# A change to a kernel

A Trainium2 kernel in raw Bass for eight cores. Each change is traced through the code before it is run; then its result is given, and at the end why.

## The inputs

From the reference program:

~~~python
kernel_name = 'mk_prb_d1_jaxref_1024_6d8bc7'
~~~

The reference program's inputs, by name, type and shape, before any split over the cores:

~~~text
L0_attn_x: float32 [8, 4096, 1024]
L0_attn_Wq: float32 [1024, 1024]
L0_attn_Wk: float32 [1024, 1024]
L0_attn_Wv: float32 [1024, 1024]
L0_attn_Wf: float32 [1024, 256]
L0_attn_g_norm_w: float32 [256]
L0_attn_Wo: float32 [1024, 1024]
L0_ffn_W_r: float32 [1024, 1024]
L0_ffn_W_k: float32 [1024, 1024]
L0_ffn_W_v: float32 [1024, 1024]
L0_ffn_mu_r: float32 [1024]
L0_ffn_mu_k: float32 [1024]
~~~

## The kernel

This version passes the check below. Parts that the changes do not touch are left out, as marked.

~~~python
import contextlib
import numpy as np
import ml_dtypes
import concourse.bass as bass
import concourse.mybir as mybir
from concourse.bass_utils import run_bass_kernel_spmd
F32 = mybir.dt.float32
BF16 = mybir.dt.bfloat16
AF = mybir.ActivationFunctionType
ALU = mybir.AluOpType
# ... lines 11 to 21 stand in the diff
    "v_pt",
    "v_PtT",
# ... lines 24 to 33 left out
    "v_Sp",
# ... lines 35 to 60 stand in the diff
            order += [(kind, 4 * s + g) for g in range(4)]
        order += [("v", 4 * s), ("v", 4 * s + 1), ("v", 4 * s + 2), ("kf", 4 * s)]
# ... lines 63 to 66 left out
    for kind in ("q", "k", "v", "kf"):
        order += [(kind, 4 * s + g) for g in range(4)]
    order += [("wo", p + g) for g in range(4)]
    for kind in ("r", "vf"):
# ... lines 71 to 75 left out
    def wait_ge(self, sem, value):
        if value > self.seen.get(sem, 0):
            self.seen[sem] = value
            self.engine.wait_ge(sem, value)
def build_program(T=4096):
    nc = bass.Bass("TRN2", target_bir_lowering=False, dynamic_dma_scratch_size=4096)
    NCH = T // 128
    NS = T // 256
    x_d = nc.dram_tensor("x", [T, 1024], F32, kind="ExternalInput").ap()
    w_d = {nm: nc.dram_tensor(nm, [1024, 1024], F32, kind="ExternalInput").ap()
           for nm in ("wq", "wk", "wv", "wo", "wrt", "wkt", "wvt")}
    w_d["wf"] = nc.dram_tensor("wf", [1024, 256], F32, kind="ExternalInput").ap()
# ... lines 88 to 90 left out
    identb_d = nc.dram_tensor("identb", [128, 128], BF16, kind="ExternalInput").ap()
# ... lines 92 to 96 left out
    with es:
# ... lines 98 to 101 left out
        w_sb = {nm: sb(nm + "_sb", [128, 8192], BF16)
                for nm in ("wq", "wk", "wv", "wo", "wrt", "wkt", "wvt")}
        w_sb["wf"] = sb("wf_sb", [128, 2048], BF16)
        identb = sb("identb_sb", [128, 128], BF16)
# ... lines 106 to 113 left out
        xnT3 = [t[:].rearrange("p (i t) -> p i t", i=8) for t in xnT]
        xr = sb("xr", [128, 2048], BF16)
        xk = sb("xk", [128, 2048], BF16)
# ... lines 117 to 121 left out
        xb = [sb("xb0", [128, 1024], F32), sb("xb1", [128, 1024], F32)]
        F_sb = [sb("F0", [128, 1024], F32), sb("F1", [128, 1024], F32)]
        t_r = sb("t_r", [128, 2048], F32)
        krelu = [sb("krelu0", [128, 512], BF16), sb("krelu1", [128, 512], BF16)]
# ... lines 126 to 135 left out
        kT = sb("kT", [128, 2048], BF16)
# ... lines 137 to 146 left out
        o_bf = [sb("o_bf0", [128, 1024], BF16), sb("o_bf1", [128, 1024], BF16)]
        oT = [sb("oT0", [128, 1024], BF16), sb("oT1", [128, 1024], BF16)]
# ... lines 149 to 161 left out
        pA = ps("pA", [128, 512])
        pL = ps("pL", [128, 512])
        pO = [ps("pO0", [128, 512]), ps("pO1", [128, 512])]
        pT = ps("pT", [128, 1024], BF16)
        S = {n: es.enter_context(nc.semaphore(n)) for n in SEMS}
        blk = es.enter_context(nc.Block())
        ORDER = dense_order(NS)
        PLACE = {kg: n for n, kg in enumerate(ORDER)}
# ... lines 170 to 175 stand in the diff
            return k_buf[:, a:a + n] if s else oT[a // 1024][:, a % 1024:a % 1024 + n]
        def r_cols(s, g):
            return t_r[:, g * 512:g * 512 + 512] if s else xb[g // 2][:, g % 2 * 512:g % 2 * 512 + 512]
# ... lines 179 to 185 stand in the diff
            else:
# ... lines 187 to 192 left out
            return v_sb if s else xn_bf
# ... lines 194 to 202 stand in the diff
        def _(e):
# ... lines 204 to 211 stand in the diff
                e.dma_start(out=x_of(c), in_=x_d[c * 128:(c + 1) * 128, :]).then_inc(
                    S["d_y%d" % j if s == 1 else "d_x%d" % j], 16)
            def last_gates(s):
                w.wait_ge(S["s_lam"], s + 1)
# ... lines 216 to 224 left out
            def store(c):
                w.wait_ge(S["v_wo"], 2 * c + 2)
                e.dma_start(out=out_d[c * 128:(c + 1) * 128, :], in_=F_of(c)[:]).then_inc(
                    S["d_out%d" % (c % 2)], 16)
# ... lines 229 to 236 stand in the diff
            def out_by_feature(c):
# ... lines 238 to 245 stand in the diff
            load_x(1)
            e.dma_start(out=identb[:], in_=identb_d).then_inc(S["d_id"], 16)
            for csrc, cdst in [(mur_d, mur), (muk_d, muk), (mask4_d, mask4),
                               (utri_d, utri), (gnw_d.partition_broadcast(128), gn)]:
                e.dma_start(out=cdst[:], in_=csrc).then_inc(S["d_const"], 16)
            load_x(2)
            load_x(3)
            def keys_by_token(s):
                w.wait_ge(S["s_k"], 4 * s + 4)
                w.wait_ge(S["t_hk"], 2 * s)
# ... lines 256 to 279 stand in the diff
            store(2 * NS - 1)
            w.wait_ge(S["d_out0"], 16 * NS)
            w.wait_ge(S["d_out1"], 16 * NS)
        @blk.gpsimd
        def _(e):
            w = Waits(e)
            def load_w(nm):
                e.dma_start(out=w_sb[nm][:].rearrange("p (i c) -> p i c", i=8),
                            in_=w_d[nm].rearrange("(i p) c -> p i c", p=128)).then_inc(S["d_" + nm], 16)
# ... lines 289 to 301 left out
            def square(s, g):
                n = 4 * s + g
                w.wait_ge(S["s_kf"], n + 1)
                w.wait_ge(S["t_vf"], 4 * s)
                w.wait_ge(S["t_r"], 8)
                e.tensor_tensor(out=kact[:, g * 512:(g + 1) * 512], in0=krelu[n % 2][:],
# ... lines 308 to 314 stand in the diff
                half = slice(h2 * 512, (h2 + 1) * 512)
                e.dma_start(out=w_sb[nm][:].rearrange("p (i c) -> p i c", i=8)[:, :, half],
                            in_=w_d[nm].rearrange("(i p) c -> p i c", p=128)[:, :, half]
                            ).then_inc(S["d_%s%d" % (nm, h2)], 16)
# ... lines 319 to 328 stand in the diff
            for s in range(NS):
                if 1 < s < NS - 1:
                    normalize(s + 1)
                for g in range(4):
                    square(s, g)
                if s == 1:
                    normalize(2)
                add_x(2 * s)
                add_x(2 * s + 1)
        @blk.tensor
        def _(e):
            w = Waits(e)
            def free_bank(kind, i):
                n = PLACE[kind, i]
                if n >= 3:
                    before, i3 = ORDER[n - 3]
                    w.wait_ge(S[EVAC[before]], COUNT[before, i3])
# ... lines 346 to 354 left out
            def by_token(kind, i, h2, wt, src, ready=None):
                free_bank(kind, i)
                bank = bank_of(kind, i)
                for d in range(8):
                    if ready is not None:
                        w.wait_ge(ready[0], ready[1] + d // 2 + 1)
                    m = e.matmul(out=bank[:], lhsT=src(d),
                                 rhs=wt[:, d * 1024 + h2 * 512:d * 1024 + h2 * 512 + 512],
                                 start=(d == 0), stop=(d == 7))
# ... lines 364 to 384 stand in the diff
            def kf(s, g):
                w.wait_ge(S["d_wkt"], 16)
# ... lines 387 to 400 stand in the diff
                w.wait_ge(S["d_wf"], 16)
                bank = pO[0] if s == 1 else pL
                if s != 1:
# ... lines 404 to 411 left out
            def decays(s):
                w.wait_ge(S["s_e"], s + 1)
                w.wait_ge(S["v_hilo"], s + 1)
                if s == 1:
                    w.wait_ge(S["v_lg"], 2)
                e.matmul(out=pL[:], lhsT=utri[:], rhs=l_hi[:], start=True, stop=False)
# ... lines 418 to 424 stand in the diff
                    w.wait_ge(S["v_am"], c)
# ... lines 426 to 429 left out
                                     rhs=q_cols(s, o, 128), start=(ii == 0), stop=(ii == 1))
# ... lines 431 to 437 stand in the diff
                                    identity=identb[:])
                m.then_inc(S["t_ST"], 1)
            def logits(c):
# ... lines 441 to 457 left out
# ... lines 458 to 468 stand in the diff
# ... lines 469 to 472 left out
                m.then_inc(S["t_hk"], 1)
# ... lines 474 to 479 left out
                m.then_inc(S["t_hv"], 1)
            def weights_by_slot(c):
                s, j = c // 2, c % 2
# ... lines 483 to 488 stand in the diff
                m.then_inc(S["t_PtT"], 1)
            def token_weights(c):
                s, j = c // 2, c % 2
                w.wait_ge(S["v_PtT"], 2 * c + 2)
# ... lines 493 to 502 left out
            def read_out(c):
# ... lines 504 to 511 left out
                for h in range(4):
# ... lines 513 to 518 left out
                    if h % 2 == 1:
                        m.then_inc(S["t_o"], 1)
# ... lines 521 to 539 stand in the diff
# ... lines 540 to 544 left out
# ... lines 545 to 612 stand in the diff
                updates(c0 - 1)
# ... lines 614 to 690 left out
            r(s, 3)
            for g in range(4):
                vf(s, g)
            for c in (c0, c1):
                wo(c, 0)
                wo(c, 1)
        @blk.vector
        def _(e):
            w = Waits(e)
# ... lines 700 to 705 left out
            def norm_stats(s):
# ... lines 707 to 716 left out
# ... lines 717 to 722 stand in the diff
                w.wait_ge(S["t_PtT"], c - 1)
                e.tensor_tensor(out=Pt[j][:], in0=sm_e[j], in1=lam[:, j * 256:(j + 1) * 256],
                                op=ALU.mult).then_inc(S["v_pt"], 1)
            def weights_by_slot(c):
                j = c % 2
                w.wait_ge(S["t_PtT"], c + 1)
# ... lines 729 to 734 left out
            def mask_b(c):
                w.wait_ge(S["t_B"], c + 1)
                w.wait_ge(S["t_o"], 2 * c)
                e.scalar_tensor_tensor(out=Bm[:], in0=pA[:], scalar=-1.0, in1=mask4[:],
                                       op0=ALU.mult, op1=ALU.mult).then_inc(S["v_bm"], 1)
# ... lines 740 to 749 left out
            def key_decay(c):
# ... lines 751 to 772 left out
            def value_state_bf(c):
# ... lines 774 to 777 left out
                for n in (0, 1):
                    half = slice(n * 256, (n + 1) * 256)
# ... lines 780 to 782 left out
            def weight_sums(c):
                j = c % 2
                w.wait_ge(S["s_sme"], c + 1)
                seq(e.reduce_sum(out=ssm[:, 4 * j:4 * j + 4],
                                 in_=sm_e[j].rearrange("p (h m) -> p h m", h=4), axis=AX))
                after()
                e.reciprocal(out=rs[:, 4 * j:4 * j + 4], in_=ssm[:, 4 * j:4 * j + 4]).then_inc(S["v_rs"], 1)
            def mean_squares(s, cols=slice(0, 8)):
                w.wait_ge(S["v_rs"], 2 * s + cols.stop // 4)
                seq(e.tensor_tensor(out=v2[:, cols], in0=rs[:, cols], in1=rs[:, cols], op=ALU.mult))
                after()
                w.wait_ge(S["s_ssq"], 8 * s + cols.stop)
                w.wait_ge(S["s_rms"], rms_before(s))
                e.tensor_tensor(out=v3[:, cols], in0=ssq[:, cols], in1=v2[:, cols], op=ALU.mult
                                ).then_inc(S["v_v3"], 1)
            def out_scale(s, cols=slice(0, 8)):
                w.wait_ge(S["s_rms"], rms_before(s) + 1 + cols.start // 4)
                w.wait_ge(S["v_osc"], 8 * s)
                seq(e.tensor_tensor(out=osc[:, cols], in0=rstd[:, cols], in1=rs[:, cols], op=ALU.mult))
                after()
            def normalize_out(c):
                j = c % 2
                for h in range(4):
                    hs = slice(h * 256, (h + 1) * 256)
                    e.scalar_tensor_tensor(out=o_bf[j][:, hs], in0=o_bf[j][:, hs],
# ... lines 808 to 814 stand in the diff
                w.wait_ge(S["s_ssq"], min(8 * s, 8))
# ... lines 816 to 819 left out
            def mix_r(s, tiles):
                w.wait_ge(S["t_r"], 4 * s)
                for i in tiles:
                    b = i * 256
                    m = e.scalar_tensor_tensor(out=xr[:, b:b + 256], in0=xk[:, b:b + 256],
                                               scalar=mur[:, i:i + 1], in1=xnT3[s % 2][:, i, 15:271],
# ... lines 826 to 832 stand in the diff
                    seq(e.tensor_tensor(out=o_bf[n][:].rearrange("p (i t) -> p i t", i=4),
# ... lines 834 to 836 left out
                for i in range(8):
                    b = i % 4 * 256
# ... lines 839 to 848 stand in the diff
# ... lines 849 to 870 left out
            def slots_by_slot(s):
                w.wait_ge(S["t_ST"], s + 1)
                w.wait_ge(S["t_B"], 2 * s)
                e.tensor_copy(out=ST[:], in_=pT[:, 0:512]).then_inc(S["v_ST"], 1)
            def logits(c):
# ... lines 876 to 878 left out
                w.wait_ge(S["s_lam"], s + 1)
# ... lines 880 to 883 left out
                e.reduce_max(out=negmax[:, j:j + 1], in_=sm_lg, axis=AX, negate=True
# ... lines 885 to 894 stand in the diff
                                       in1=bank_of("vf", n)[:], op0=ALU.add, op1=ALU.mult
                                       ).then_inc(S["v_vf"], 1)
            def add_attention(c, h2):
                j = c % 2
                f = F_of(c)[:, h2 * 512:(h2 + 1) * 512]
                w.wait_ge(S["t_wo"], 2 * c + h2 + 1)
# ... lines 901 to 912 stand in the diff
            seq(e.memset(xnT3[0][:, :, 15], 0.0))
# ... lines 914 to 920 stand in the diff
# ... lines 921 to 926 left out
# ... lines 927 to 985 stand in the diff
# ... lines 986 to 1065 left out
            out_scale(s, first)
# ... lines 1067 to 1075 stand in the diff
                add_attention(c, 0)
                add_attention(c, 1)
        @blk.scalar
        def _(e):
# ... lines 1080 to 1086 left out
            def norm_rstd(s):
# ... lines 1088 to 1093 left out
                e.activation(out=lnr[:], in_=lnr[:], func=AF.Exp, scale=-0.5).then_inc(S["s_rstd"], 1)
            def q(s, g):
                w.wait_ge(S["t_q"], COUNT["q", 4 * s + g])
                if s > 1:
                    w.wait_ge(S["t_lg"], 2 * s)
# ... lines 1099 to 1119 stand in the diff
                e.copy(out=v_of(s)[:, g * 512:(g + 1) * 512], in_=bank_of("v", 4 * s + g)[:]
                       ).then_inc(S["s_v"], 1)
            def kf(s, g):
                n = 4 * s + g
                w.wait_ge(S["t_kf"], n + 1)
# ... lines 1125 to 1132 stand in the diff
                    w.wait_ge(S["v_mixk"], 18)
# ... lines 1134 to 1143 left out
            def decays(s):
                w.wait_ge(S["t_d"], s + 1)
                w.wait_ge(S["v_pt"], 2 * s)
                w.wait_ge(S["d_row"], 16 * s)
                seq(e.activation(out=lam[:], in_=pL[:], func=AF.Exp))
                e.activation(out=linv[:], in_=pL[:], func=AF.Exp, scale=-1.0).then_inc(S["s_lam"], 1)
            def softmax_exp(c):
                j = c % 2
                w.wait_ge(S["v_max"], c + 1)
                w.wait_ge(S["v_pt"], c - 1)
                w.wait_ge(S["v_hilo"], 2)
                w.wait_ge(S["s_gate"], 2)
                e.activation(out=sm_e[j], in_=sm_lg, func=AF.Exp, bias=negmax[:, j:j + 1]
# ... lines 1157 to 1163 stand in the diff
                    w.wait_ge(S["t_o"], 2 * c + half + 1)
                    e.copy(out=o_bf[j][:, half * 512:(half + 1) * 512], in_=pO[half][:]
                           ).then_inc(S["s_ocp"], 1)
            def squares(c):
                s, j = c // 2, c % 2
# ... lines 1169 to 1185 stand in the diff
                        scratch = k_buf[:, hs]
                    e.activation(out=scratch, in_=o_bf[j][:, hs], func=AF.Square,
                                 accum_out=ssq[:, 4 * j + h:4 * j + h + 1]).then_inc(S["s_ssq"], 1)
            def out_rstd(s, cols=slice(0, 8)):
                w.wait_ge(S["v_v3"], rms_before(s) + 1 + cols.start // 4)
                w.wait_ge(S["v_osc"], 8 * s)
                seq(e.activation(out=rstd[:, cols], in_=v3[:, cols], func=AF.Ln, scale=1.0 / 256.0,
                                 bias=c_eps[:, 0:1]))
                after()
                e.activation(out=rstd[:, cols], in_=rstd[:, cols], func=AF.Exp, scale=-0.5
# ... lines 1196 to 1208 stand in the diff
            q(0, 0)
# ... lines 1210 to 1213 left out
# ... lines 1214 to 1261 stand in the diff
# ... lines 1262 to 1287 left out
            s, c0, c1 = NS - 1, NCH - 2, NCH - 1
# ... lines 1289 to 1313 left out
            r(s, 2)
            squares(c1)
            r(s, 3)
            out_rstd(s, slice(4, 8))
    return nc
def _prep_inputs(inputs):
    f32 = np.float32
    x = np.ascontiguousarray(np.asarray(inputs["L0_attn_x"], dtype=f32))
# ... lines 1322 to 1351 left out
~~~

## The check

Each version is built for the chip and then run in the instruction-level simulator with its race detector on. The run must end, and the outputs must be finite and agree with the reference within bounds. A version can fail by a data race, a semaphore race, a deadlock, NaN or inf, wrong values, a read of memory that it has not written, or a refusal by the build. The simulator fills memory that was never written with NaN and refuses most reads of bytes that still belong to an earlier tile.

## Change 1, to the kernel above

~~~diff
--- before.py
+++ after.py
@@ -11,11 +11,13 @@
 AX = mybir.AxisListType.X
 EPS = 1e-5
 SCALE = 0.0625
+ROOT_HALF = 0.5 ** 0.5
 SEMS = (
     "d_id", "d_const", "d_x0", "d_x1", "d_y0", "d_y1", "d_F0", "d_F1", "d_out0", "d_out1",
     "d_row", "d_lbc", "d_letc", "d_kT", "d_xT0", "d_xT1", "d_oT0", "d_oT1",
-    "d_wq0", "d_wq1", "d_wk", "d_wrt", "d_wf", "d_wv", "d_wkt", "d_wvt0", "d_wvt1", "d_wo",
+    "d_wq0", "d_wq1", "d_wk0", "d_wk1", "d_wrt0", "d_wrt1", "d_wf", "d_wv0", "d_wv1", "d_wkt", "d_wvt0", "d_wvt1", "d_wo",
     "v_seq",
+    "v_xT",
     "v_init",
     "v_ln",
     "v_mixr", "v_mixk",
@@ -35,26 +37,26 @@
     "v_ST",
     "v_lg",
     "v_max",
-    "v_wvt",
     "v_vf",
     "v_wo",
     "s_seq", "s_rstd", "s_q", "s_k", "s_r", "s_v", "s_kf", "s_ocp", "s_ssq", "s_rms",
-    "s_e", "s_l", "s_lam", "s_gate", "s_sme", "s_xT",
+    "s_e", "s_l", "s_lam", "s_gate", "s_sme", "s_xT", "s_oT",
     "g_xn", "g_kact",
     "t_q", "t_k", "t_r", "t_v", "t_kf", "t_vf", "t_wo", "t_f", "t_d",
-    "t_A", "t_ST", "t_lg", "t_hk", "t_hv", "t_PtT", "t_B", "t_o", "t_xT",
+    "t_A", "t_ST", "t_lg", "t_hk", "t_hv", "t_PtT", "t_B", "t_o", "t_xT", "t_oT",
 )
 EVAC = {"q": "s_q", "k": "s_k", "r": "s_r", "v": "s_v", "kf": "s_kf", "vf": "v_vf", "wo": "v_wo"}
 def dense_order(ns):
-    order = [("q", g) for g in (0, 1, 4, 5, 2, 3, 6, 7)]
-    for kind in ("k", "r"):
-        order += [(kind, g) for g in range(8)]
-    order += [("v", g) for g in range(4)]
+    order = []
+    for kind in ("q", "k"):
+        order += [(kind, g) for g in (0, 1, 4, 5, 2, 3, 6, 7)]
+    for kind in ("v", "r"):
+        order += [(kind, g) for g in (0, 2, 4, 6, 1, 3, 5, 7)]
     order += [("kf", g) for g in range(4)]
-    order += [("vf", g) for g in range(4)]
-    order += [("v", 4), ("v", 5), ("kf", 4), ("v", 6), ("kf", 5), ("v", 7), ("kf", 6), ("kf", 7)]
+    order += [("vf", g) for g in (0, 2, 1, 3)]
+    for kind in ("kf", "vf"):
+        order += [(kind, 4 + g) for g in range(4)]
     order += [("wo", g) for g in range(4)]
-    order += [("vf", 4 + g) for g in range(4)]
     for s in range(2, ns - 1):
         p = 4 * (s - 1)
         for kind in ("q", "k", "r"):
@@ -170,6 +172,8 @@
         COUNT = {kg: sum(1 for o in ORDER[:n + 1] if o[0] == kg[0]) for n, kg in enumerate(ORDER)}
         q_first = F_sb[1][:].bitcast(BF16)
         t_e1 = o_bf[1][:].bitcast(F32)
+        xk_second = F_sb[0][:].bitcast(BF16)
+        x_third = xr[:].bitcast(F32)
         def q_cols(s, a, n):
             return q_buf[:, a:a + n] if s else q_first[:, a:a + n]
         def k_cols(s, a, n):
@@ -179,7 +183,9 @@
         def x_of(c):
             if c // 2 == 1:
                 return t_r[:, c % 2 * 1024:c % 2 * 1024 + 1024]
-            return F_sb[c % 2][:] if c // 2 == 2 else xb[c % 2][:]
+            if c // 2 == 2:
+                return F_sb[1][:] if c % 2 else x_third
+            return xb[c % 2][:]
         def wait_x(w, s, j):
             if s == 1:
                 w.wait_ge(S["d_y%d" % j], 16)
@@ -194,9 +200,11 @@
         def xr_of(s):
             return kact if s == 1 else xr
         def xk_of(s):
-            return xr if s == 1 else xk
+            return xk_second if s == 1 else xk
         def rms_before(s):
             return s + (s > 0)
+        def bank_T(n):
+            return pA[:].bitcast(BF16) if n % 2 else pT[:]
         def bank_of(kind, i):
             return pD[PLACE[kind, i] % 3]
         @blk.sync
@@ -204,8 +212,12 @@
             w = Waits(e)
             def load_x(c):
                 s, j = c // 2, c % 2
-                if s == 2:
-                    w.wait_ge(S["t_lg"], 2 * j)
+                if c == 4:
+                    w.wait_ge(S["d_wvt0"], 16)
+                    w.wait_ge(S["t_r"], 8)
+                if c == 5:
+                    w.wait_ge(S["d_wvt1"], 16)
+                    w.wait_ge(S["t_lg"], 2)
                 if s > 2:
                     w.wait_ge(S["d_out%d" % j], 16)
                     w.wait_ge(S["g_xn"], c - 1)
@@ -229,8 +241,9 @@
             def tokens_by_feature(c):
                 s, j = c // 2, c % 2
                 w.wait_ge(S["g_xn"], c + 1)
-                w.wait_ge(S["t_v"], 4 * (s - 1))
+                w.wait_ge(S["t_v"], 8 if s == 2 else 4 * (s - 1))
                 w.wait_ge(S["t_f"], s - 1)
+                w.wait_ge(S["s_ssq"], 8)
                 w.wait_ge(S["v_mixk"], 9 * (s - 1))
                 e.dma_start_transpose(out=xnT3[s % 2][:, :, 16 + j * 128:144 + j * 128],
                                       in_=xn_bf[:, j * 1024:(j + 1) * 1024]).then_inc(S["d_xT%d" % j], 16)
@@ -238,8 +251,6 @@
                 j = c % 2
                 w.wait_ge(S["v_osc"], 4 * c + 4)
                 w.wait_ge(S["t_wo"], 2 * (c - 1))
-                w.wait_ge(S["t_A"], 2)
-                w.wait_ge(S["t_xT"], 6)
                 e.dma_start_transpose(out=oT[j][:].rearrange("p (i t) -> p i t", i=8), in_=o_bf[j][:]
                                       ).then_inc(S["d_oT%d" % j], 16)
             load_x(0)
@@ -256,24 +267,28 @@
                 e.dma_start_transpose(out=kT[:].rearrange("p (n f) -> p n f", n=16), in_=k_buf[:]
                                       ).then_inc(S["d_kT"], 16)
             last_gates(0)
-            load_x(4)
-            load_x(5)
-            for s in range(1, NS):
+            last_gates(1)
+            for c in (4, 5):
+                load_x(c)
+            for c in (4, 5):
+                tokens_by_feature(c)
+            for c in (0, 1):
+                store(c)
+            for c in (6, 7):
+                load_x(c)
+            for s in range(2, NS):
                 keys_by_token(s)
                 out_by_feature(2 * s - 2)
                 out_by_feature(2 * s - 1)
                 if s < NS - 1:
                     tokens_by_feature(2 * s + 2)
                     tokens_by_feature(2 * s + 3)
-                if 1 < s < NS - 2:
+                if s < NS - 2:
                     load_x(2 * s + 4)
                     load_x(2 * s + 5)
                 last_gates(s)
                 store(2 * s - 2)
                 store(2 * s - 1)
-                if s == 1:
-                    load_x(6)
-                    load_x(7)
             out_by_feature(2 * NS - 2)
             out_by_feature(2 * NS - 1)
             store(2 * NS - 2)
@@ -308,7 +323,7 @@
                                 in1=krelu[n % 2][:], op=ALU.mult).then_inc(S["g_kact"], 1)
             def add_x(c):
                 j = c % 2
-                w.wait_ge(S["v_vf"], 2 * c + 2)
+                w.wait_ge(S["v_vf"], max(COUNT["vf", 2 * c], COUNT["vf", 2 * c + 1]))
                 e.dma_start(out=F_of(c)[:], in_=x_d[c * 128:(c + 1) * 128, :], accum_op=ALU.add
                             ).then_inc(S["d_F%d" % j], 16)
             def load_half(nm, h2):
@@ -319,10 +334,14 @@
             load_half("wq", 0)
             load_half("wq", 1)
             normalize(0)
-            load_w("wk")
+            load_half("wk", 0)
             normalize(1)
-            for nm in ("wrt", "wf", "wv", "wkt"):
-                load_w(nm)
+            load_half("wk", 1)
+            load_w("wf")
+            for nm in ("wv", "wrt"):
+                load_half(nm, 0)
+                load_half(nm, 1)
+            load_w("wkt")
             load_half("wvt", 0)
             load_half("wvt", 1)
             load_w("wo")
@@ -364,21 +383,22 @@
                 m.then_inc(S["t_" + kind], 1)
             def q(s, g):
                 w.wait_ge(S["d_wq%d" % (g // 2)], 16)
-                w.wait_ge(S["s_xT"], min(2 * s + 2, 4))
+                w.wait_ge(S["s_xT"], min(s + 1, 2))
+                w.wait_ge(S["v_xT"], min(s + 1, 2))
                 w.wait_ge(S["d_xT0"], 16 * (s - 1))
                 w.wait_ge(S["d_xT1"], 16 * (s - 1))
                 by_feature("q", s, g, w_sb["wq"], lambda d: xnT3[s % 2][:, d, 16:272])
             def k(s, g):
-                w.wait_ge(S["d_wk"], 16)
+                w.wait_ge(S["d_wk%d" % (g // 2)], 16)
                 by_feature("k", s, g, w_sb["wk"], lambda d: xnT3[s % 2][:, d, 16:272])
             def r(s, g):
-                w.wait_ge(S["d_wrt"], 16)
+                w.wait_ge(S["d_wrt%d" % (g % 2)], 16)
                 w.wait_ge(S["v_mixr"], 8 * s + 8)
                 j = g // 2
                 by_token("r", 4 * s + g, g % 2, w_sb["wrt"],
                          lambda d: xr_of(s)[:, d * 256 + j * 128:d * 256 + j * 128 + 128])
             def v(s, g):
-                w.wait_ge(S["d_wv"], 16)
+                w.wait_ge(S["d_wv%d" % (g % 2)], 16)
                 j = g // 2
                 by_token("v", 4 * s + g, g % 2, w_sb["wv"],
                          lambda d: xnT3[s % 2][:, d, 16 + j * 128:144 + j * 128])
@@ -387,14 +407,15 @@
                 w.wait_ge(S["v_mixk"], 9 * s + 8)
                 by_feature("kf", s, g, w_sb["wkt"], lambda d: xk_of(s)[:, d * 256:(d + 1) * 256])
             def vf(s, g):
-                w.wait_ge(S["v_wvt"], 2 * (g % 2) + 2)
+                w.wait_ge(S["d_wvt%d" % (g % 2)], 16)
                 j = g // 2
                 by_token("vf", 4 * s + g, g % 2, w_sb["wvt"],
                          lambda d: kact[:, d * 256 + j * 128:d * 256 + j * 128 + 128],
                          ready=(S["g_kact"], 4 * s))
             def wo(c, h2):
                 w.wait_ge(S["d_wo"], 16)
-                w.wait_ge(S["d_oT%d" % (c % 2)], 16 * (c // 2 + 1))
+                w.wait_ge(S["s_oT"], min(c + 1, 2))
+                w.wait_ge(S["d_oT%d" % (c % 2)], 16 * (c // 2))
                 by_token("wo", 2 * c + h2, h2, w_sb["wo"],
                          lambda d: oT[c % 2][:, d * 128:(d + 1) * 128])
             def gates(s):
@@ -418,7 +439,8 @@
                 e.matmul(out=pL[:], lhsT=utri[:], rhs=l_lo[:], start=False, stop=True).then_inc(S["t_d"], 1)
             def scores(c):
                 s, j = c // 2, c % 2
-                w.wait_ge(S["s_k"], 4 * s + 4)
+                w.wait_ge(S["s_k"], COUNT["k", 4 * s + 3])
+                w.wait_ge(S["s_xT"], 4)
                 if j == 0:
                     w.wait_ge(S["v_bm"], c)
                 else:
@@ -431,7 +453,8 @@
                 m.then_inc(S["t_A"], 1)
             def slots_by_slot(s):
                 w.wait_ge(S["v_PtT"], 4 * s)
-                w.wait_ge(S["s_xT"], 6)
+                w.wait_ge(S["s_xT"], 4)
+                w.wait_ge(S["s_oT"], min(s, 2))
                 w.wait_ge(S["v_Sp"], s + 1)
                 for n in range(4):
                     m = e.transpose(out=pT[:, n * 128:(n + 1) * 128], in_=Sp[:, n * 128:(n + 1) * 128],
@@ -458,11 +481,11 @@
                 m.then_inc(S["t_lg"], 1)
             def updates(c):
                 s, j = c // 2, c % 2
-                w.wait_ge(S["s_xT"], 6)
+                w.wait_ge(S["s_xT"], min(4 + 2 * s, 6))
                 w.wait_ge(S["s_e"], 2)
-                w.wait_ge(S["d_kT"], 16 * s)
+                w.wait_ge(S["d_kT"], 16 * (s - 1))
                 w.wait_ge(S["v_Sp"], s + 1)
-                w.wait_ge(S["s_v"], 4 * s + 2 * j + 2)
+                w.wait_ge(S["s_v"], COUNT["v", 4 * s + 2 * j + 1])
                 w.wait_ge(S["s_ocp"], 2 * c)
                 for h in range(4):
                     for ii in (0, 1):
@@ -483,6 +506,8 @@
                 w.wait_ge(S["v_pt"], c + 1)
                 w.wait_ge(S["v_ST"], s + 1)
                 w.wait_ge(S["v_PtT"], 2 * c)
+                if c > 2:
+                    w.wait_ge(S["s_oT"], 2)
                 for n in (0, 1):
                     m = e.transpose(out=pT[:, n * 128:(n + 1) * 128], in_=Pt[j][:, n * 128:(n + 1) * 128],
                                     identity=identb[:])
@@ -521,19 +546,36 @@
             def first_tokens(c):
                 w.wait_ge(S["d_id"], 16)
                 w.wait_ge(S["g_xn"], c + 1)
-                w.wait_ge(S["s_xT"], c)
+                w.wait_ge(S["v_xT" if c % 2 else "s_xT"], c // 2)
                 for i in range(8):
-                    m = e.transpose(out=pT[:, i * 128:(i + 1) * 128],
+                    m = e.transpose(out=bank_T(c)[:, i * 128:(i + 1) * 128],
                                     in_=xn_bf[:, c % 2 * 1024 + i * 128:c % 2 * 1024 + i * 128 + 128],
                                     identity=identb[:])
                 m.then_inc(S["t_xT"], 1)
             def first_keys(n):
-                w.wait_ge(S["s_k"], 2 * n + 2)
+                w.wait_ge(S["s_k"], COUNT["k", 2 * n + 1])
+                w.wait_ge(S["s_xT"], 2)
+                w.wait_ge(S["v_xT"], 2)
+                for i in range(8):
+                    m = e.transpose(out=bank_T(n)[:, i * 128:(i + 1) * 128],
+                                    in_=k_cols(0, n * 1024 + i * 128, 128), identity=identb[:])
+                m.then_inc(S["t_xT"], 1)
+            def second_keys(n):
+                w.wait_ge(S["s_k"], 8)
+                w.wait_ge(S["v_PtT"], 4)
                 w.wait_ge(S["s_xT"], 4 + n)
                 for i in range(8):
                     m = e.transpose(out=pT[:, i * 128:(i + 1) * 128],
-                                    in_=k_cols(0, n * 1024 + i * 128, 128), identity=identb[:])
+                                    in_=k_cols(1, n * 1024 + i * 128, 128), identity=identb[:])
                 m.then_inc(S["t_xT"], 1)
+            def first_out(c):
+                w.wait_ge(S["v_osc"], 4 * c + 4)
+                w.wait_ge(S["s_xT"], 6)
+                w.wait_ge(S["v_PtT"], 4 + 2 * c)
+                for i in range(8):
+                    m = e.transpose(out=pT[:, i * 128:(i + 1) * 128],
+                                    in_=o_bf[c][:, i * 128:(i + 1) * 128], identity=identb[:])
+                m.then_inc(S["t_oT"], 1)
             first_tokens(0)
             first_tokens(1)
             q(0, 0)
@@ -545,68 +587,77 @@
             for s in (0, 1):
                 q(s, 2)
                 q(s, 3)
-            for g in range(4):
-                k(0, g)
+            for s in (0, 1):
+                k(s, 0)
+                k(s, 1)
+            k(0, 2)
+            k(0, 3)
             first_keys(0)
-            k(1, 0)
+            k(1, 2)
             first_keys(1)
-            for g in (1, 2, 3):
-                k(1, g)
-            for s in (0, 1):
-                for g in range(4):
-                    r(s, g)
             gates(0)
+            k(1, 3)
+            gates(1)
             scores(0)
-            gates(1)
-            for g in range(4):
-                v(0, g)
+            v(0, 0)
+            scores(1)
+            v(0, 2)
             decays(0)
-            scores(1)
+            v(1, 0)
+            v(1, 2)
             slots_by_slot(0)
+            v(0, 1)
+            logits(0)
+            v(0, 3)
+            updates(0)
+            v(1, 1)
+            weights_by_slot(0)
+            v(1, 3)
+            r(0, 0)
+            token_weights(0)
+            r(0, 2)
+            read_out(0)
+            logits(1)
+            r(1, 0)
+            r(1, 2)
+            updates(1)
+            weights_by_slot(1)
+            r(0, 1)
+            decays(1)
+            r(0, 3)
+            token_weights(1)
+            second_keys(0)
+            r(1, 1)
+            r(1, 3)
+            read_out(1)
+            second_keys(1)
+            scores(2)
             kf(0, 0)
             kf(0, 1)
-            logits(0)
-            updates(0)
+            scores(3)
+            first_out(0)
             kf(0, 2)
+            slots_by_slot(1)
             kf(0, 3)
-            weights_by_slot(0)
-            vf(0, 0)
-            token_weights(0)
-            vf(0, 1)
-            read_out(0)
-            logits(1)
-            vf(0, 2)
-            vf(0, 3)
-            decays(1)
-            updates(1)
-            weights_by_slot(1)
-            v(1, 0)
-            token_weights(1)
-            v(1, 1)
-            scores(2)
-            kf(1, 0)
-            read_out(1)
-            v(1, 2)
-            scores(3)
-            kf(1, 1)
-            v(1, 3)
-            slots_by_slot(1)
-            kf(1, 2)
-            kf(1, 3)
             logits(2)
             updates(2)
-            wo(0, 0)
-            wo(0, 1)
+            vf(0, 0)
+            vf(0, 2)
             weights_by_slot(2)
-            wo(1, 0)
-            wo(1, 1)
-            vf(1, 0)
+            vf(0, 1)
+            vf(0, 3)
             token_weights(2)
-            vf(1, 1)
+            kf(1, 0)
             read_out(2)
+            first_out(1)
             logits(3)
-            vf(1, 2)
-            vf(1, 3)
+            for g in (1, 2, 3):
+                kf(1, g)
+            for g in range(4):
+                vf(1, g)
+            for c in (0, 1):
+                wo(c, 0)
+                wo(c, 1)
             for s in range(2, NS - 1):
                 c0, c1 = 2 * s, 2 * s + 1
                 q(s, 0)
@@ -717,6 +768,10 @@
                 after()
                 e.tensor_scalar_mul(out=negm[:], in0=mv[:].rearrange("p (j n) -> p j n", j=2)[:, :, 0],
                                     scalar1=-1.0).then_inc(S["v_ln"], 1)
+            def first_tokens(s):
+                w.wait_ge(S["t_xT"], 2 * s + 2)
+                e.tensor_copy(out=xnT3[s][:, :, 144:272],
+                              in_=bank_T(1).rearrange("p (i t) -> p i t", i=8)).then_inc(S["v_xT"], 1)
             def weights(c):
                 s, j = c // 2, c % 2
                 w.wait_ge(S["s_sme"], c + 1)
@@ -808,7 +863,8 @@
                                            scalar=osc[:, 4 * j + h:4 * j + h + 1], in1=gn[:],
                                            op0=ALU.mult, op1=ALU.mult).then_inc(S["v_osc"], 1)
             def mix_difference(s):
-                w.wait_ge(S["s_xT"], min(2 * s + 2, 4))
+                w.wait_ge(S["s_xT"], min(s + 1, 2))
+                w.wait_ge(S["v_xT"], min(s + 1, 2))
                 w.wait_ge(S["d_xT0"], 16 * (s - 1))
                 w.wait_ge(S["d_xT1"], 16 * (s - 1))
                 w.wait_ge(S["t_kf"], 4 * s)
@@ -826,7 +882,8 @@
                                                op0=ALU.mult, op1=ALU.add)
                     m.then_inc(S["v_mixr"], 1)
             def mix_second():
-                w.wait_ge(S["s_xT"], 4)
+                w.wait_ge(S["s_xT"], 2)
+                w.wait_ge(S["v_xT"], 2)
                 w.wait_ge(S["v_mixk"], 9)
                 for n in (0, 1):
                     t = slice(4 * n, 4 * n + 4)
@@ -839,10 +896,9 @@
                     e.scalar_tensor_tensor(out=kact[:, i * 256:i * 256 + 256], in0=o_bf[i // 4][:, b:b + 256],
                                            scalar=mur[:, i:i + 1], in1=xnT3[1][:, i, 15:271],
                                            op0=ALU.mult, op1=ALU.add).then_inc(S["v_mixr"], 1)
-                w.wait_ge(S["t_r"], 4)
                 for i in range(8):
                     b = i % 4 * 256
-                    e.scalar_tensor_tensor(out=xr[:, i * 256:i * 256 + 256], in0=o_bf[i // 4][:, b:b + 256],
+                    e.scalar_tensor_tensor(out=xk_second[:, i * 256:i * 256 + 256], in0=o_bf[i // 4][:, b:b + 256],
                                            scalar=muk[:, i:i + 1], in1=xnT3[1][:, i, 15:271],
                                            op0=ALU.mult, op1=ALU.add).then_inc(S["v_mixk"], 1)
                 e.tensor_copy(out=xnT3[0][:, :, 15], in_=xnT3[1][:, :, 271]).then_inc(S["v_mixk"], 1)
@@ -885,10 +941,11 @@
                              ).then_inc(S["v_max"], 1)
             def gated_ffn(s, g):
                 n = 4 * s + g
-                w.wait_ge(S["t_vf"], n + 1)
-                w.wait_ge(S["s_r"], n + 1)
+                w.wait_ge(S["t_vf"], COUNT["vf", n])
+                w.wait_ge(S["s_r"], COUNT["r", n])
                 if s == 1:
-                    w.wait_ge(S["g_xn"], 6)
+                    w.wait_ge(S["t_kf"], 8)
+                    w.wait_ge(S["g_xn"], 4 + g // 2 * 2)
                 else:
                     w.wait_ge(S["d_out%d" % (g // 2)], 16 * s)
                 e.scalar_tensor_tensor(out=F_of(2 * s + g // 2)[:, g % 2 * 512:g % 2 * 512 + 512], in0=r_cols(s, g), scalar=1.0,
@@ -901,12 +958,6 @@
                 w.wait_ge(S["d_F%d" % j], 16 * (c // 2 + 1))
                 e.tensor_tensor(out=f, in0=bank_of("wo", 2 * c + h2)[:], in1=f, op=ALU.add
                                 ).then_inc(S["v_wo"], 1)
-            def halve_wvt(h2):
-                w.wait_ge(S["d_wvt%d" % h2], 16)
-                for n in (0, 1):
-                    t = w_sb["wvt"][:].rearrange("p (i c) -> p i c", i=8)[
-                        :, n * 4:n * 4 + 4, h2 * 512:(h2 + 1) * 512]
-                    e.tensor_scalar_mul(out=t, in0=t, scalar1=0.5).then_inc(S["v_wvt"], 1)
             for t, val in ((c_eps, EPS), (c_one, 1.0), (letc, 0.0), (G, 0.0), (Gv, 0.0), (Hbf, 0.0),
                            (Hv, 0.0), (PtTz[0], 0.0), (PtTz[1], 0.0)):
                 seq(e.memset(t[:], val))
@@ -914,7 +965,9 @@
             after()
             e.memset(krelu[0][:], 0.0).then_inc(S["v_init"], 1)
             norm_stats(0)
+            first_tokens(0)
             norm_stats(1)
+            first_tokens(1)
             w.wait_ge(S["d_const"], 16 * 5)
             first, last = slice(0, 4), slice(4, 8)
             mix_difference(0)
@@ -927,59 +980,54 @@
             slots(0)
             split_log(1)
             slots_by_slot(0)
-            halve_wvt(0)
             logits(0)
             key_state(0)
             weights(0)
             value_state(0)
             weights_by_slot(0)
-            halve_wvt(1)
-            gated_ffn(0, 0)
+            key_decay(0)
             mask_b(0)
-            key_decay(0)
-            gated_ffn(0, 1)
             logits(1)
             value_state_bf(0)
-            gated_ffn(0, 2)
+            weight_sums(0)
             weights(1)
-            weight_sums(0)
-            weight_sums(1)
-            gated_ffn(0, 3)
-            mean_squares(0, first)
-            weights_by_slot(1)
             key_state(1)
             value_state(1)
-            mask_b(1)
+            weights_by_slot(1)
+            mean_squares(0, first)
             key_decay(1)
             slots(1)
+            mask_b(1)
+            out_scale(0, first)
+            normalize_out(0)
+            value_state_bf(1)
             mask_a(2)
-            value_state_bf(1)
+            weight_sums(1)
             mask_a(3)
             slots_by_slot(1)
-            out_scale(0, first)
-            normalize_out(0)
-            norm_stats(2)
+            mean_squares(0, last)
+            out_scale(0, last)
+            normalize_out(1)
             logits(2)
             key_state(2)
-            mean_squares(0, last)
             weights(2)
             value_state(2)
-            out_scale(0, last)
-            normalize_out(1)
             weights_by_slot(2)
-            add_attention(0, 0)
-            add_attention(0, 1)
-            add_attention(1, 0)
-            add_attention(1, 1)
-            gated_ffn(1, 0)
+            gated_ffn(0, 0)
+            key_decay(2)
+            gated_ffn(0, 2)
             mask_b(2)
-            key_decay(2)
-            gated_ffn(1, 1)
+            gated_ffn(0, 1)
+            gated_ffn(0, 3)
             logits(3)
             value_state_bf(2)
-            gated_ffn(1, 2)
-            gated_ffn(1, 3)
             weight_sums(2)
+            norm_stats(2)
+            for g in range(4):
+                gated_ffn(1, g)
+            for c in (0, 1):
+                add_attention(c, 0)
+                add_attention(c, 1)
             for s in range(2, NS - 1):
                 c0, c1 = 2 * s, 2 * s + 1
                 weights(c0 - 1)
@@ -1067,9 +1115,9 @@
             normalize_out(c0)
             mean_squares(s, last)
             gated_ffn(s, 0)
-            gated_ffn(s, 1)
             out_scale(s, last)
             normalize_out(c1)
+            gated_ffn(s, 1)
             gated_ffn(s, 2)
             gated_ffn(s, 3)
             for c in (c0, c1):
@@ -1099,21 +1147,22 @@
                 e.activation(out=q_cols(s, g * 512, 512), in_=bank_of("q", 4 * s + g)[:],
                              func=AF.Silu).then_inc(S["s_q"], 1)
             def k(s, g):
-                w.wait_ge(S["t_k"], 4 * s + g + 1)
+                w.wait_ge(S["t_k"], COUNT["k", 4 * s + g])
                 if s > 1:
                     w.wait_ge(S["t_A"], 2 * s)
-                    w.wait_ge(S["d_kT"], 16 * (s - 1))
+                    w.wait_ge(S["t_xT"], 8)
+                    w.wait_ge(S["d_kT"], 16 * (s - 2))
                 e.activation(out=k_cols(s, g * 512, 512), in_=bank_of("k", 4 * s + g)[:],
                              func=AF.Silu).then_inc(S["s_k"], 1)
             def r(s, g):
-                w.wait_ge(S["t_r"], 4 * s + g + 1)
+                w.wait_ge(S["t_r"], COUNT["r", 4 * s + g])
                 w.wait_ge(S["g_xn"], 4)
                 if s > 1:
                     w.wait_ge(S["v_vf"], 4 * s)
                 e.activation(out=r_cols(s, g), in_=bank_of("r", 4 * s + g)[:],
                              func=AF.Tanh, scale=0.5).then_inc(S["s_r"], 1)
             def v(s, g):
-                w.wait_ge(S["t_v"], 4 * s + g + 1)
+                w.wait_ge(S["t_v"], COUNT["v", 4 * s + g])
                 w.wait_ge(S["t_xT"], 4)
                 if s > 1:
                     w.wait_ge(S["t_o"], 4 * s)
@@ -1125,8 +1174,8 @@
                 w.wait_ge(S["g_kact"], n - 1)
                 if s > 1:
                     w.wait_ge(S["s_ssq"], 8 * s)
-                e.activation(out=krelu[n % 2][:], in_=bank_of("kf", n)[:], func=AF.Relu
-                             ).then_inc(S["s_kf"], 1)
+                e.activation(out=krelu[n % 2][:], in_=bank_of("kf", n)[:], func=AF.Relu,
+                             scale=ROOT_HALF).then_inc(S["s_kf"], 1)
             def gate_log(s):
                 w.wait_ge(S["t_f"], s + 1)
                 if s == 1:
@@ -1157,7 +1206,9 @@
                              ).then_inc(S["s_sme"], 1)
             def read_out(c):
                 j = c % 2
-                w.wait_ge(S["d_oT%d" % j], 16 * (c // 2))
+                if c // 2 == 1:
+                    w.wait_ge(S["t_oT"], c - 1)
+                w.wait_ge(S["d_oT%d" % j], 16 * (c // 2 - 1))
                 w.wait_ge(S["v_mixk"], 18)
                 w.wait_ge(S["v_Sp"], c + 1 if c < 2 else 2)
                 for half in (0, 1):
@@ -1169,17 +1220,18 @@
                 w.wait_ge(S["s_ocp"], 2 * c + 2)
                 w.wait_ge(S["v_v3"], rms_before(s))
                 if s == 0:
-                    w.wait_ge(S["t_kf"], 4)
+                    w.wait_ge(S["t_v"], 8)
+                    w.wait_ge(S["t_f"], 1)
                 elif s < NS - 1:
                     w.wait_ge(S["g_kact"], 4 * s + 4)
                 else:
                     w.wait_ge(S["t_A"], NCH)
-                    w.wait_ge(S["d_kT"], 16 * (NS - 1))
+                    w.wait_ge(S["d_kT"], 16 * (NS - 2))
                 w.wait_ge(S["s_ssq"], 4 * c)
                 for h in range(4):
                     hs = slice(h * 256, (h + 1) * 256)
                     if s == 0:
-                        scratch = xk[:, hs]
+                        scratch = xnT3[0][:, h, 16:272]
                     elif s < NS - 1:
                         scratch = krelu[h // 2][:, h % 2 * 256:h % 2 * 256 + 256]
                     else:
@@ -1196,13 +1248,21 @@
                              ).then_inc(S["s_rms"], 1)
             def first_keys(n):
                 w.wait_ge(S["t_xT"], 5 + n)
+                e.copy(out=kT[:, n * 1024:(n + 1) * 1024], in_=bank_T(n)).then_inc(S["s_xT"], 1)
+            def second_keys(n):
+                w.wait_ge(S["t_xT"], 7 + n)
+                w.wait_ge(S["t_hk"], 2)
                 e.copy(out=kT[:, n * 1024:(n + 1) * 1024], in_=pT[:]).then_inc(S["s_xT"], 1)
+            def first_out(c):
+                w.wait_ge(S["t_oT"], c + 1)
+                w.wait_ge(S["t_A"], 2)
+                w.wait_ge(S["t_xT"], 6)
+                e.copy(out=oT[c][:], in_=pT[:]).then_inc(S["s_oT"], 1)
             def first_tokens(s):
-                for c in (2 * s, 2 * s + 1):
-                    w.wait_ge(S["t_xT"], c + 1)
-                    w.wait_ge(S["v_init"], 1)
-                    e.copy(out=xnT3[s][:, :, 16 + c % 2 * 128:144 + c % 2 * 128],
-                           in_=pT[:].rearrange("p (i t) -> p i t", i=8)).then_inc(S["s_xT"], 1)
+                w.wait_ge(S["t_xT"], 2 * s + 1)
+                w.wait_ge(S["v_init"], 1)
+                e.copy(out=xnT3[s][:, :, 16:144],
+                       in_=bank_T(0).rearrange("p (i t) -> p i t", i=8)).then_inc(S["s_xT"], 1)
             norm_rstd(0)
             first_tokens(0)
             norm_rstd(1)
@@ -1214,48 +1274,59 @@
             for s in (0, 1):
                 q(s, 2)
                 q(s, 3)
-            for g in range(4):
-                k(0, g)
+            for s in (0, 1):
+                k(s, 0)
+                k(s, 1)
+            k(0, 2)
+            k(0, 3)
             first_keys(0)
-            k(1, 0)
+            k(1, 2)
             first_keys(1)
-            for g in (1, 2, 3):
-                k(1, g)
-            for s in (0, 1):
-                for g in range(4):
-                    r(s, g)
             gate_log(0)
+            k(1, 3)
+            gate_log(1)
             v(0, 0)
+            v(0, 2)
+            decays(0)
+            v(1, 0)
+            v(1, 2)
             v(0, 1)
-            gate_log(1)
-            v(0, 2)
             v(0, 3)
-            decays(0)
+            softmax_exp(0)
+            v(1, 1)
+            v(1, 3)
+            r(0, 0)
+            r(0, 2)
+            read_out(0)
+            softmax_exp(1)
+            r(1, 0)
+            squares(0)
+            r(1, 2)
+            r(0, 1)
+            decays(1)
+            out_rstd(0, slice(0, 4))
+            r(0, 3)
+            second_keys(0)
+            r(1, 1)
+            r(1, 3)
+            read_out(1)
+            second_keys(1)
+            squares(1)
             kf(0, 0)
             kf(0, 1)
-            softmax_exp(0)
+            first_out(0)
+            out_rstd(0, slice(4, 8))
             kf(0, 2)
             kf(0, 3)
-            read_out(0)
-            softmax_exp(1)
-            squares(0)
-            decays(1)
-            out_rstd(0, slice(0, 4))
-            v(1, 0)
-            v(1, 1)
+            softmax_exp(2)
             kf(1, 0)
-            read_out(1)
-            v(1, 2)
-            squares(1)
+            read_out(2)
+            first_out(1)
             kf(1, 1)
-            v(1, 3)
+            softmax_exp(3)
             kf(1, 2)
             kf(1, 3)
             norm_rstd(2)
-            softmax_exp(2)
-            out_rstd(0, slice(4, 8))
-            read_out(2)
-            softmax_exp(3)
             squares(2)
             for s in range(2, NS - 1):
                 c0, c1 = 2 * s, 2 * s + 1
~~~

### Trace

1. Hunks in the diff's order.
   - Constants and `SEMS`: `ROOT_HALF`, `v_xT`, `s_oT`, `t_oT`, half semaphores for wk, wrt and wv; `v_wvt` goes.
   - `dense_order`: a new order over the pD banks for k, v, r, kf, vf, wo.
   - Aliases: `xk_second` on F_sb[0], `x_third` on xr, `bank_T` on pA/pT.
   - Sync queue: waits in `load_x` and `tokens_by_feature`; s=1 key and first-output DMA transposes dropped; new order.
   - GpSimd: `add_x` count, weight halves.
   - PE: waits by COUNT, `second_keys`, `first_out`, new order.
   - Vector: `first_tokens`, `gated_ffn` waits, `halve_wvt` gone, new order.
   - Scalar: `scale=ROOT_HALF`, new scratch, new order.

2. Does the halving of wvt survive? `func=AF.Relu, scale=ROOT_HALF` makes relu(x)·√0.5, and `square` multiplies krelu by itself, giving 0.5·relu². vf is linear in kact, so the factor replaces `halve_wvt`. vf now waits on `d_wvt%d`, which its `load_half` increments. Closed.

3. Do the PE, the evacuating engine and `dense_order` agree? k positions 0,1,4,5,2,3,6,7: PE runs k(0,0),(0,1),(1,0),(1,1),(0,2),(0,3),(1,2),(1,3), and scalar the same. v is 0,2,4,6,1,3,5,7, r likewise; both queues match. vf is 0,2,1,3; vector runs gated_ffn (0,0),(0,2),(0,1),(0,3). Counts: first_keys(1) needs k 3, COUNT 6; updates(0) needs v 0 and 1, COUNT 5; updates(1), 6. `add_x(0)` takes max(1,3)=3, `add_x(1)` max(2,4)=4. All agree.

4. Can `bank_T(1)` = pA collide? PE first_tokens(1) fills pA, t_xT=2; vector waits `2 * s + 2`, copies, v_xT=1. first_tokens(3) waits v_xT 1. first_keys(1) waits v_xT 2, scalar reads it and raises s_xT to 4, and `scores` waits `s_xT`, 4 before writing pA. The bitcast gives 1024 bf16 in one 2 KiB bank, and a transpose writes its input dtype, which the Trainium skill's PSUM page allows. Vector reads its own xnT3 write only after `v_xT` in `mix_difference` and `mix_second`, as the VectorE page's read-after-write warning demands. Closed.

5. pT through the new transposes. slots_by_slot(0) waits s_xT 4. second_keys(0) waits v_PtT 4 and s_xT 4; second_keys(1) s_xT 5. first_out(0) waits s_xT 6 and v_PtT 4. slots_by_slot(1) waits `min(s, 2)` = 1 of s_oT. weights_by_slot(2) waits v_ST 2. first_out(1) waits v_PtT 6; weights_by_slot(3) and slots_by_slot(2) wait s_oT 2. No writer enters before the reader finishes.

6. kT, k_buf and oT. second_keys overwrites kT after `t_hk`, 2; updates(2) waits s_xT 6. The first DMA into kT is now s=2, so `16 * (s - 1)` is 16 there, and `16 * (NS - 2)` at the end matches NS-2 DMAs. k(2) overwrites k_buf after t_xT 8 and t_A 4. oT held k of s=0; first_out waits t_A 2 and t_xT 6. wo(2) wants d_oT 16, the first DMA now being c=2, which waits t_wo 2. read_out(2) overwrites o_bf[0] after t_oT 1; read_out(4) waits d_oT 16. Consistent.

7. F_sb[0] now holds xk for s=1 until kf(1,3): does gated_ffn(0,0) destroy it first? `F_of`'s body is left out. Its uses show the layout: s=0 waits on no store, load_x(6) into xb[0] waits only the first `d_out0`, and r_cols(0) is xb. That fits F_of(0), F_of(1) being xb. For s=1 the new `t_kf`, 8 covers F_sb[0], and g_xn 6 for g=2,3 covers x(5) in F_sb[1]. The old F_sb tenant x(4) moved to xr, so no load enters it. On these lines it holds.

8. xr as x(4): load_x(4) waits t_r 8; r(1) reads kact, so r(0) was the last xr reader. mix_r(2) comes after mix_difference(2)'s d_xT waits, which follow g_xn 5 and 6. x(5) waits t_lg 2, as F_sb[1] did before.

9. Scratch `xnT3[0][:, h, 16:272]`: PE readers q, k, v and gates(0) are covered by t_v 8 and t_f 1. Vector readers of mixing finish by v_mixk 18, awaited by scalar read_out(0). Rewriting by c=1 waits s_ssq 4. The DMA into it for c=4 waits `s_ssq`, 8. Column 15 stays untouched.

10. Is there a cycle? mean_squares(0,last) follows vector slots_by_slot(1), which needs PE slots_by_slot(1), which needs s_oT 1, that is scalar first_out(0), placed before scalar out_rstd(0,last). PE first_out(0) needs normalize_out(0), placed earlier on vector. PE kf(0,2) reuses the r(1,3) bank, already evacuated. vf(0,3) needs gated_ffn(0,0), which precedes mask_b(2); kf(1,0) needs gated_ffn(0,2), also before it.
    gated_ffn(1,2) waits g_xn 6: normalize(2) follows square(1,·), which follows add_x(1) at v_vf 4; norm_stats(2) precedes gated_ffn(1,0), and norm_rstd(2) follows kf(1,3). Sync issues x(4), x(5) before any store. normalize's own waits are left out. No cycle appears.

11. The moves of key_decay(0), (1), (2) ahead of mask_b lose mask_b's `t_B` wait as a shield. key_decay's body is left out, so what it overwrites is undecided. mask_b waits t_B for pA, which PE wrote; nothing printed links it to the key state. Likewise slots(1) now precedes mask_b(1); scalar read_out(1) already waits v_Sp 2, so slots(1) could not have depended on that evacuation.

12. Weight halves: k uses `g // 2`, matching q's column halves; r and v use `g % 2`, the h2 slice. The names exist in SEMS and each is loaded. In the tail, gated_ffn(s,1) moves behind normalize_out(c1); scalar out_rstd needs v_v3 and v_osc, both already raised, so no block.

13. Weighing: every printed reuse closes. The riskiest new access is the F_sb[0] alias, closed by `t_kf`, 8 together with the implied F_of layout; the remaining doubt is the reordered key_decay and other left-out waits. The forecast is that it passes.

Verdict before the run: it passes the check (chance of passing: 77 in 100).

### Result

The version failed with a semaphore race.

~~~text
SemaphoreRace: DVE (I-9099) waits for semaphore $106 d_F0 >= 16, which can be met by Pool (I-547) (incremented it to 16) and also by Pool (I-567) (incremented it to 32): on hardware the wait may pass after either.
~~~

## Trying a fix

DVE I-9099 is likely the wait for `d_F0` 16 in `add_attention(0, 0)`; Pool I-547 and I-567 are then the DMAs of `add_x(0)` and `add_x(2)`, which raise it to 16 and 32. `add_x(2)` waits only for `v_vf` 6. The change moved the four `gated_ffn(1, g)` ahead of `add_attention(0, 0)` on the vector queue, so that count arrives before DVE reaches its wait. Nor is I-567 ordered after I-547's increment: sharing the Pool queue does not order DMA completions. `d_F1` has the same fault with `add_x(1)` and `add_x(3)`. A repair can order each increment after the previous one. A Pool wait in `add_x` does that for both semaphores; restoring the vector order would conflict with the PE's later `wo`.

~~~diff
--- before.py
+++ after.py
@@ -325,4 +325,5 @@
                 j = c % 2
                 w.wait_ge(S["v_vf"], max(COUNT["vf", 2 * c], COUNT["vf", 2 * c + 1]))
+                w.wait_ge(S["d_F%d" % j], 16 * (c // 2))
                 e.dma_start(out=F_of(c)[:], in_=x_d[c * 128:(c + 1) * 128, :], accum_op=ALU.add
                             ).then_inc(S["d_F%d" % j], 16)
~~~

Before `add_x(c)` the Pool waits for `16 * (c // 2)`, the exact sum of the earlier DMAs on that parity, so 32 is ordered after 16 on `d_F0` and `d_F1`, and likewise later. The first pair waits for zero. Every awaited DMA was issued earlier on the same queue and depends on nothing after it, so no cycle arises. The remaining risk is a hidden second fault, such as the back-to-back `last_gates` or the moved `key_decay`, whose bodies are left out. Chance of passing: 76 in 100.

The patched version passed the check.

The pass confirms that the added Pool wait removes the reported race; each increment of `d_F0` or `d_F1` now follows the landing of the one before. It does not test the moved `key_decay` or `last_gates` separately, and the patched version was not run on a chip. The fault is cured and the new vector order stays; given up is having two `add_x` DMAs of one parity in flight together.

## Why change 1 failed

An increment that a wait did not count is safe when ordered after that wait or after the increments it counted. Before the change, the vector order gave the first protection: attention was added ahead of `gated_ffn(1, 0)`. A run on a chip could give wrong values: by the Trainium skill's DMA page, two DMAs in flight on one semaphore can fill a count early, so Vector could update F mid-accumulate (not run).

The trace in hindsight. No step visited `add_attention`'s `w.wait_ge(S["d_F%d" % j], 16 * (c // 2 + 1))`. Of `add_x`, step 3 checked the counts of `v_vf` that it waits for, and those hold, but not which semaphore each call increments. Step 10 used the chain from `add_x(1)` through `normalize(2)` to the later work without asking what `add_x(2)` increments.

The diff showed it: four `add_attention` calls leave their place ahead of `gated_ffn(1, 0)` and return, as a loop, after the `gated_ffn(1, g)` loop. On the PE, `wo(0, 0)` also moved behind all of `vf(1, g)`, so the wait is reached late.

Step 13's "every printed reuse closes" is therefore false: it weighed buffers and banks but not the reuse of a semaphore.

To carry over. When a reorder moves a consumer's wait behind work that releases the next DMA on the same semaphore, check whether that DMA can increment before the wait passes. DMAs that one wait counts together may share a semaphore. A DMA that the wait does not count needs another semaphore, or an order that keeps its increment behind the wait or behind the increments that the wait counts.
